# A change to a kernel

A Trainium2 kernel in raw Bass for eight cores. Each change is traced through the code before it is run; then its result is given, and at the end why.

## The inputs

From the reference program:

~~~python
kernel_name = 'mk_recurrent_d1_jaxref_1024_1fc029'
def setup_inputs(seed: int = 0):
    np.random.seed(seed)
    _w = jnp.asarray
    def _L0_attn_setup():
        import jax, jax.numpy as jnp
        import numpy as np
        import math
        D_MODEL = 1024
        NUM_HEADS = 16
        def alibi_slopes(num_heads):
            x = (2 ** 8) ** (1.0 / num_heads)
            return jnp.array([1.0 / x ** (i + 1) for i in range(num_heads)], dtype=jnp.float32)
        key = jax.random.key(seed)
        k1, k2 = jax.random.split(key)
        x = jax.random.normal(k1, (4, 2048, D_MODEL), dtype=jnp.float32)
        W_kqv = jax.random.normal(k2, (3 * D_MODEL, D_MODEL), dtype=jnp.float32) * (1.0 / math.sqrt(D_MODEL))
        return {'x': x, 'W_kqv': W_kqv}
    _L0_attn_in = _L0_attn_setup()
    def _L0_ffn_setup():
        import jax, jax.numpy as jnp
        import numpy as np
        B, S, DIM = (4, 4096, 1024)
        BASE_COUPLING = 0.1
        NUM_CYCLES = 3
        def _gelu(x):
            return jax.nn.gelu(x, approximate=False)
        def _coupling_net(h, w1, b1, w2, b2, w3, b3, w4, b4):
            h = _gelu(h @ w1 + b1)
            h = _gelu(h @ w2 + b2)
            h = _gelu(h @ w3 + b3)
            return jax.nn.sigmoid(h @ w4 + b4)
        def _global_net(h, w1, b1, w2, b2, w3, b3):
            h = _gelu(h @ w1 + b1)
            h = _gelu(h @ w2 + b2)
            return jax.nn.sigmoid(h @ w3 + b3)
        def _twist(x):
            o_r, o_i, p_r, p_i = jnp.split(x, 4, axis=-1)
            return jnp.concatenate([p_r, -p_i, -o_r, o_i], axis=-1)
        key = jax.random.key(seed)
        ks = jax.random.split(key, 9)
        d = DIM
        def w(k, fan_in, fan_out):
            return jax.random.normal(k, (fan_in, fan_out), dtype=jnp.float32) / np.sqrt(fan_in).astype(np.float32)
        inp = {'x': jax.random.normal(ks[0], (B, S, d), dtype=jnp.float32)}
        cn_dims = [(d, d), (d, d // 2), (d // 2, d // 4), (d // 4, 1)]
        for i, (a, b) in enumerate(cn_dims):
            inp[f'cn_w{i + 1}'] = w(ks[1 + i], a, b)
            inp[f'cn_b{i + 1}'] = jnp.zeros((b,), dtype=jnp.float32)
        gc_dims = [(d, d // 2), (d // 2, d // 4), (d // 4, 1)]
        for i, (a, b) in enumerate(gc_dims):
            inp[f'gc_w{i + 1}'] = w(ks[5 + i], a, b)
            inp[f'gc_b{i + 1}'] = jnp.zeros((b,), dtype=jnp.float32)
        inp['adaptive_range'] = jnp.full((1,), 0.2, dtype=jnp.float32)
        return inp
    _L0_ffn_in = _L0_ffn_setup()
    _d = {
        "L0_attn_x": _L0_attn_in["x"],
        "L0_attn_W_kqv": _L0_attn_in["W_kqv"],
        "L0_ffn_cn_w1": _L0_ffn_in["cn_w1"],
        "L0_ffn_cn_b1": _L0_ffn_in["cn_b1"],
        "L0_ffn_cn_w2": _L0_ffn_in["cn_w2"],
        "L0_ffn_cn_b2": _L0_ffn_in["cn_b2"],
        "L0_ffn_cn_w3": _L0_ffn_in["cn_w3"],
        "L0_ffn_cn_b3": _L0_ffn_in["cn_b3"],
        "L0_ffn_cn_w4": _L0_ffn_in["cn_w4"],
        "L0_ffn_cn_b4": _L0_ffn_in["cn_b4"],
        "L0_ffn_gc_w1": _L0_ffn_in["gc_w1"],
        "L0_ffn_gc_b1": _L0_ffn_in["gc_b1"],
        "L0_ffn_gc_w2": _L0_ffn_in["gc_w2"],
        "L0_ffn_gc_b2": _L0_ffn_in["gc_b2"],
        "L0_ffn_gc_w3": _L0_ffn_in["gc_w3"],
        "L0_ffn_gc_b3": _L0_ffn_in["gc_b3"],
        "L0_ffn_adaptive_range": _L0_ffn_in["adaptive_range"],
    }
    _x0 = _d["L0_attn_x"]
    _d["L0_attn_x"] = jax.random.normal(jax.random.fold_in(jax.random.key(seed), 1), (8, 4096, 1024), dtype=_x0.dtype)
    del _x0
    return _d
~~~

## The kernel

This version passes the check below. Parts that the changes do not touch are left out, as marked.

~~~python
import math
import numpy as np
import concourse.bass as bass
import concourse.mybir as mybir
from concourse.bass_utils import run_bass_kernel_spmd
F32 = mybir.dt.float32
BF16 = mybir.dt.bfloat16
AF = mybir.ActivationFunctionType
AOP = mybir.AluOpType
AX = mybir.AxisListType
S, D, H, HD = 4096, 1024, 16, 64
NT = S // 128
NF = D // 128
NC = S // 512
NP = H // 2
TE_ = 256
NE = S // TE_
EPS = 1e-5
MARGIN = 3.0
SKIP_T = 65.0
NCORES = 8
KIB = 1024
VW = 66
SLOPES = [2.0 ** (-(h + 1) / 2.0) for h in range(H)]
N0 = [max(0, math.ceil((S - 128 - SKIP_T / SLOPES[h]) / 128.0)) for h in range(H)]
N0P = [min(N0[2 * p], N0[2 * p + 1]) for p in range(NP)]
CH = list(range(NC - 1, -1, -1))
PARTNER = [4, 5, 6, 7, 0, 1, 2, 3]
NEG = (2, 3, 4, 5)
NEGSRC = (6, 0)
NXT, NXN, NPF, NPB, NST, NQL, NQR, NJN = 7, 8, 4, 6, 3, 3, 6, 3
LAG = 5
NORM_ACT = 4
FIRST = 3
WORDER = [5, 7, 1, 6, 0, 4, 2]
WSLOT = {5: 0, 7: 1, 6: 2, 1: 3, 0: 4, 4: 0, 2: 1}
SMALL = (0, 1, 2)
SBASE = {0: 0, 1: 2, 2: 5}
PAR = {5: 0, 7: 1, 6: 0, 4: 1}
BEFORE = {6: 5, 4: 7}
WHL_ORDER = [3, 5, 7, 1, 0, 2, 6, 4]
NETS = []
for _k in range(NE + 2):
    NETS += [x for x in ((_k, 1), (_k - 1, 2), (_k - 2, 3)) if 0 <= x[0] < NE]
NET = {x: i for i, x in enumerate(NETS)}
WIDE = [x for x in NETS if x[1] < 3]
WNO = {x: i for i, x in enumerate(WIDE)}
TOKS = [x for x in NETS if x[1] > 1]
TOK = {x: i for i, x in enumerate(TOKS)}
NN = len(NETS)
UVS = [(e, i) for e in range(NE) for i in range(8)]
UVN = {x: i for i, x in enumerate(UVS)}
EARLY_UV = 8
UVB = [n % 2 for n in range(EARLY_UV)] + [n % 3 for n in range(EARLY_UV, len(UVS))]
UVP = [max([m for m in range(n) if UVB[m] == UVB[n]], default=None) for n in range(len(UVS))]
G1 = ((0, 4), (4, 6), (6, 8))
OUT_DVE = ()
# ... lines 58 to 75 left out
class Plan:
    def __init__(self):
        self.pe, self.act, self.dve = [], [], []
        self.groups, self.slot, self.before = [], [], []
        self.jobs, self.steps = [], []
        self.job_first, self.job_last = {}, {}
        self.step_last, self.pair_last = {}, {}
        self.units, self.uidx = [], {}
        self.qring, self.pair_units = [], {}
        self.in_slot = {}
        self.n_av = 0
        self.outs, self.pending = [], []
        self.build()
    def k_units(self, p, c):
        return [("K", p, c), ("V", p, c)] if c >= N0P[p] // 4 else []
    def parts(self, u):
        if u[0] == "V":
            return 4 * u[2] + 4 - max(N0P[u[1]], 4 * u[2])
        return 4
    def flat(self, units):
        return [("U", u, i, self.parts(u)) for u in units for i in range(self.parts(u))]
    def note(self, u):
        self.uidx[u] = len(self.units)
        self.units.append(u)
        self.pair_units[u[1]] = self.uidx[u]
        if u[0] == "Q":
            self.qring.append(u)
    def emit(self, item):
        self.pe.append(item)
        if item[2] == item[3] - 1:
            self.note(item[1])
            self.dve.append(("U", item[1]))
    def step_groups(self, p, c):
        out = []
        for half in range(2):
            gs = split([(hh, nt) for hh in range(2) for nt in range(N0[2 * p + hh], NT)])
            out += [(p, c, half, blocks, i == 0, i == len(gs) - 1) for i, blocks in enumerate(gs)]
        return out
# ... lines 114 to 133 left out
    def job_groups(self, g):
        if g >= len(self.groups):
            return NT
        return len(self.step_groups(self.groups[g][0], 0)) // 2
# ... lines 138 to 156 left out
    def join(self, p, c):
        self.outs.append((p, c))
        self.pending += [("join", (p, c), i) for i in range(p == FIRST, 3)]
    def join_some(self, n):
        if self.job_groups(self.n_av) >= 4:
            self.dve += self.pending[:n]
            self.pending = self.pending[n:]
    def rounds(self, descs, todo):
        n = (len(descs) + 1) // 2
        need = {}
        for i, d in enumerate(descs):
            need.setdefault(("Q", d[0], d[1]), i // 2 - 2)
            for c in CH:
                for u in self.k_units(d[0], c):
                    need.setdefault(u, i // 2 - 2)
        due = [0] * n
        for i, item in enumerate(todo):
            r = max(0, min(n - 1, need.get(item[1], n - 1)))
            due[r] = max(due[r], i + 1)
        done = 0
        for r in range(n):
            for d in descs[2 * r:2 * r + 2]:
                g = self.score(d, self.turn % 3)
                self.act.append(("E", g))
                if g in self.late:
                    self.act.append(self.late[g])
                self.turn += 1
            want = max(len(todo) * (r + 1) // n, max(due[:r + 1]))
            self.values(len(self.groups) - LAG, todo[done:want])
            self.join_some(1)
            done = max(done, want)
    def clock_tasks(self, load_units, descs, drain_units):
        task = {}
        def add(name, engine, us, rank, *after):
            assert name not in task, name
            task[name] = (engine, us, rank, [a for a in after if a is not None])
        last = None
        extra = {1: [("w", 0)], 17: [("w1", 0)], 19: [("w1", 1)], 21: [("w1", 2)], 23: [("w1", 3)], 31: [("w2",), ("gw",)]}
        size = {"w": 6.0, "w1": 4.0, "w2": 10.0, "gw": 9.0}
        for li in range(NT):
            add(("x", li), "DMA", 2.1, 0, last, ("normed", li - NXT) if li >= NXT else None)
            last = ("x", li)
            for w in extra.get(li, ()):
                add(w, "DMA", size[w[0]], 0, last)
                last = w
        prev, bank = None, []
        for li in range(NT):
            s, k = li // 2, li // 4
            on_act, out_dve = li < NORM_ACT, li in OUT_DVE
            add(("stats", li), "DVE", 1.4, 3, ("x", li), ("stats", li - 1) if li else None,
                ("aggr", s - 2) if s >= 2 else None)
            if li % 2:
                add(("aggr", s), "DVE", 0.6, 2, ("stats", li), ("rstd", s - 2) if s >= 2 else None)
                add(("rstd", s), "POOL", 1.9, 0, ("aggr", s), ("normed", li - 2) if li >= 2 + NORM_ACT else None)
            add(("normed", li), "ACT" if on_act else "POOL", 1.2, 0, ("rstd", s),
                ("normed", li - 1) if li else None, ("T", li - NXN) if li >= NXN else None,
                ("G", (li - NXN) // 4) if li >= NXN else None)
            free = bank[-2] if len(bank) >= 2 else None
            add(("T", li), "PE", 0.56, 1, ("normed", li), prev, free)
            add(("T out", li), "DVE" if out_dve else "ACT", 1.15 if out_dve else 1.0, 0, ("T", li),
                ("T out", li - 1) if li else None)
            bank.append(("T out", li))
            prev = ("T", li)
            if li % 4 == 3:
                add(("G", k), "PE", 1.0, 3, prev, bank[-2])
                add(("G out", k), "DVE", 0.3, 1, ("G", k))
                bank.append(("G out", k))
                prev = ("G", k)
        part = None
        for n, u in enumerate(load_units):
            size = self.parts(u)
            for i in range(size):
                add(("U", u, i, size), "PE", 0.45, 4, part, ("T out", 4 * CH.index(u[2]) + 3), ("w", 0),
                    ("U out", load_units[n - 1]) if n and i == 0 else None)
                part = ("U", u, i, size)
            add(("U out", u), "DVE", 0.75, 1, part)
        job, steps = -1, 0
        for g, (p, c, half, blocks, is_first, is_last) in enumerate(descs):
            job += is_first
            keys = [("U out", u) for cc in CH for u in self.k_units(p, cc)]
            add(("S", g), "PE", 0.35, 2, ("S", g - 1) if g else None, ("E", g - 2) if g >= 2 else None,
                ("U out", ("Q", p, c)), *keys)
            add(("E", g), "ACT", 0.92, 1, ("S", g), ("E", g - 1) if g else None, ("AV", g - NPF) if g >= NPF else None)
            add(("AV", g), "PE", 0.4, 2, ("E", g), ("AV", g - 1) if g else None,
                ("A", job - 1) if is_first and job else None)
            if is_last:
                add(("A", job), "DVE", 0.45, 0, ("AV", g))
                if half == 1:
                    add(("O", (p, c)), "DVE", 1.2, 4, ("A", job), ("store", steps - NST) if steps >= NST else None)
                    add(("store", steps), "SP", 1.5, 0, ("O", (p, c)))
                    steps += 1
        done = len(descs) - 1
        units = load_units[-1]
        add(("global", 1), "PE", 1.9, 0, ("G out", NC - 1), ("gw",), ("U out", units))
        add(("global act", 1), "ACT", 1.0, 0, ("global", 1), ("E", done))
        add(("global", 2), "PE", 0.5, 0, ("global act", 1))
        add(("global act", 2), "ACT", 0.5, 0, ("global", 2))
        add(("global", 3), "PE", 0.2, 0, ("global act", 2))
        add(("global act", 3), "ACT", 0.3, 0, ("global", 3))
        add(("context",), "DVE", 0.5, 0, ("global act", 3))
        for e in range(NE):
            add(("negate", e), "DVE", 0.6, 2, ("T out", 2 * e + 1), ("negate", e - 1) if e else None,
                ("uv", UVN[(e - 2, 7)]) if e >= 2 else None)
        for n, (e, i) in enumerate(UVS):
            add(("uv", n), "PE", 1.71, 6 + e, ("uv", n - 1) if n else None,
                ("move", UVP[n]) if UVP[n] is not None else None,
                ("T out", NT - 1) if n < 2 else None, ("G out", NC - 1) if n < 2 else None,
                ("E", done) if UVB[n] == 2 else None,
                ("T out", 2 * e + 1), ("w1", i % 4), ("negate", e) if i >= 4 else None)
            add(("move", n), "ACT", 0.55, 2, ("uv", n), ("move", n - 1) if n else None,
                ("gelu1", NET[(e - 4, 3)], 2) if e >= 4 and i < 4 else None,
                ("pre3", e - 3, 1) if e >= 3 and i >= 4 else None, ("store", steps - 1) if (e, i) == (1, 4) else None)
        for n, (e, c) in enumerate(NETS):
            for j, (f0, f1) in enumerate(G1):
                if c == 1:
                    src = ("move", UVN[(e, (f1 - 1) // 2)])
# ... lines 273 to 277 left out
            for h in range(2):
                add(("layer2", n, h), "PE", 1.74, 5, ("gelu1", n, 2), ("w2",), ("E", done),
                    ("layer2", n, 0) if h else (("layer2", n - 1, 1) if n else None),
                    ("gelu2", n - 1, h) if n else None)
# ... lines 282 to 304 left out
        for e in range(NE):
# ... lines 306 to 311 left out
            add(("lin", e), "POOL", 11.0, 0, ("token", NET[(e, 2)]), ("lin", e - 1) if e else ("context",),
                ("scalars", e - 2) if e >= 2 else None, ("normed", NT - 1))
            add(("scalars", e), "DVE", 0.5, 2, ("lin", e), ("token", NET[(e, 3)]), ("gate in", 2 * e - 1) if e else None)
            for t in (2 * e, 2 * e + 1):
                add(("x again", t), "DMA", 3.0, 0, ("gate in", t - 2) if t >= 2 else ("normed", NT - 1),
                    ("x again", t - 1) if t else None)
                add(("gate in", t), "DVE", 2.65, 3, ("scalars", e), ("x again", t), ("gate in", t - 1) if t else None,
                    ("gate", t - 2) if t >= 2 else None)
                add(("tanh", t), "ACT", 1.05, 5, ("gate in", t), ("gate", t - 1) if t else None)
                add(("gate", t), "DVE", 1.25, 2, ("tanh", t))
        part = None
        for n, u in enumerate(drain_units):
            size = self.parts(u)
            for i in range(size):
                add(("U", u, i, size), "PE", 0.43 if u[0] != "V" else 0.49, 30, part, ("uv", len(UVS) - 1),
                    ("move", len(UVS) - 1 - (n + 1) % 2) if n < 2 else ("U out", drain_units[n - 2]) if i == 0 else None)
                part = ("U", u, i, size)
            add(("U out", u), "DVE" if u[0] == "V" else "ACT", 0.72 if u[0] == "V" else 0.6, 2, part)
        return task
    def in_time(self, task):
        free = {"DMA": 5.0, "DVE": 0.0, "ACT": 3.0, "PE": 0.0, "POOL": 0.0, "SP": 0.0}
        end, out = {}, []
        waits = {name: len(t[3]) for name, t in task.items()}
        users = {}
        for name, t in task.items():
            for a in t[3]:
                users.setdefault(a, []).append(name)
        ready = {k: [] for k in free}
        for name, n in waits.items():
            if n == 0:
                ready[task[name][0]].append((0.0, task[name][2], name))
        while True:
            best = None
            for engine, names in ready.items():
                for at, rank, name in names:
                    key = (max(free[engine], at), rank)
                    if best is None or key < best[0]:
                        best = (key, engine, (at, rank, name))
            if best is None:
                break
            (start, _), engine, item = best
            ready[engine].remove(item)
            name = item[2]
            end[name] = start + task[name][1]
            free[engine] = end[name]
            out.append((start, engine, name))
            for u in users.get(name, ()):
                waits[u] -= 1
                if waits[u] == 0:
                    at = max(end[a] for a in task[u][3]) + 0.15
                    ready[task[u][0]].append((at, task[u][2], u))
        assert len(out) == len(task), [n for n in task if n not in end][:5]
        return out
    def build(self):
        load_units = []
        for c in CH:
            load_units += self.k_units(FIRST, c) + [("Q", FIRST, c)]
        descs = [d for c in CH for d in self.step_groups(FIRST, c)]
        drain_units = [u for c in CH for u in self.k_units(5, c)] + [("Q", 5, c) for c in CH[:3]]
        self.clock = order = self.in_time(self.clock_tasks(load_units, descs, drain_units))
        self.late = {}
        self.sp = []
        for start, engine, name in sorted(order, key=lambda x: x[0]):
            kind = name[0]
            if kind == "S":
                self.score(descs[name[1]], 1 + name[1] % 2)
            elif engine == "PE":
                self.pe.append(name)
                self.n_av += kind == "AV"
                if kind == "U" and name[2] == name[3] - 1:
                    self.note(name[1])
            elif engine == "ACT":
                if kind == "tanh" and name[1] >= 2 * NE - 2:
                    self.late[len(descs) + (6, 11)[name[1] % 2]] = name
                else:
                    self.act.append(name if kind != "U out" else ("U", name[1]))
            elif engine == "DVE":
                self.dve.append(name if kind != "U out" else ("U", name[1]))
            elif kind in ("x", "store"):
# ... lines 391 to 394 left out
        self.pending = [("gate in", a, 0), ("gate in", a, 1), ("gate in", b, 0), ("gate in", b, 1)] + late[2:]
        self.ngl, self.njl, self.nsl, self.nul = len(descs), len(self.jobs), len(self.steps), len(load_units)
        self.nud = self.nul + len(drain_units)
        self.turn = 0
        kv = [[u for c in CH for u in self.k_units(p, c)] for p in range(NP)]
        descs, fill = [], [("Q", 5, CH[3])]
        for i, c in enumerate(CH):
            descs += self.step_groups(5, c)
            fill += kv[7][2 * i:2 * i + 2]
            if i + 4 < NC:
                fill.append(("Q", 5, CH[i + 4]))
        self.rounds(descs, self.flat(fill + kv[1] + [("Q", 7, CH[0]), ("Q", 1, CH[0])]))
        descs, fill = [], []
        for i, c in enumerate(CH):
            for p in (7, 1):
                descs += self.step_groups(p, c)
            if i + 1 < NC:
                fill += [("Q", p, CH[i + 1]) for p in (7, 1)]
            fill += kv[6][2 * i:2 * i + 2]
        self.rounds(descs, self.flat(fill + kv[0] + [("Q", 6, CH[0]), ("Q", 0, CH[0])]))
        descs, fill, more = [], [], kv[4] + kv[2]
        for i, c in enumerate(CH):
            for p in (6, 0):
                descs += self.step_groups(p, c)
            if i + 1 < NC:
                fill += [("Q", p, CH[i + 1]) for p in (6, 0)]
            fill += more[len(more) * i // NC:len(more) * (i + 1) // NC]
        self.rounds(descs, self.flat(fill + [("Q", p, CH[0]) for p in (4, 2)]))
        descs, fill = [], []
        for i, c in enumerate(CH):
            for p in (4, 2):
                descs += self.step_groups(p, c)
# ... lines 427 to 431 left out
PLAN = Plan()
def build_program():
    nc = bass.Bass("TRN2", target_bir_lowering=False, dynamic_dma_scratch_size=8192)
    def inp(name, shape, dtype=F32):
        return nc.dram_tensor(name, shape, dtype, kind="ExternalInput").ap()
# ... lines 437 to 449 left out
    out_h = nc.dram_tensor("out", [S, D], F32, kind="ExternalOutput").ap()
    s_s = nc.dram_tensor("s_s", [S, 128], F32, kind="Internal").ap()
    g_s = nc.dram_tensor("g_s", [S, D], F32, kind="Internal").ap()
    def small(name, shape, dtype=F32):
        return nc.alloc_sbuf_tensor(name, shape, dtype).ap()
# ... lines 455 to 482 left out
    TOP = nc.sbuf_usable_end
    def at(name, shape, dtype, off_kib):
        off = int(off_kib * KIB)
        size = shape[1] * (4 if dtype == F32 else 2)
        assert A0 + off + size <= TOP, (name, A0, off, size, TOP)
        return nc.alloc_sbuf_tensor_at(name, shape, dtype, offset=A0 + off).ap()
    XB = at("XB", [128, NF * S], BF16, 0)
    WT = at("WT", [128, NT * H], F32, 207.5)
    WHL = at("WHL", [128, NT * H * 2], BF16, 209.5)
# ... lines 492 to 494 left out
    XNEG = [at(f"XNEG{i}", [128, 4 * TE_], BF16, 74.5 + 2 * i) for i in range(2)]
    W1 = at("W1", [128, NF * D], BF16, 78.5)
    U = [at(f"U{i}", [128, NF * TE_], F32, 94.5 + 8 * i) for i in range(4)]
    V = [at(f"V{i}", [128, NF * TE_], F32, 126.5 + 8 * i) for i in range(3)]
    GW1 = at("GW1", [128, NF * 512], BF16, 150.5)
    PRE = at("PRE", [128, NF * TE_], F32, 158.5)
# ... lines 501 to 508 left out
    XF = [at(f"XF{i}", [128, D], F32, 187.5 + 4 * i) for i in range(2)]
    Y = [at(f"Y{i}", [128, D], F32, 195.5 + 4 * i) for i in range(2)]
    TY = at("TY", [128, D], F32, 203.5)
    GW3 = at("GW3", [128, 2 * 128], BF16, 211.5)
    XT = [at(f"XT{i}", [128, D], F32, 187.5 + 4 * i if i < 5 else 142.5 + 4 * (i - 5)) for i in range(NXT)]
    XN = [at(f"XN{i}", [128, D], BF16, 110.5 + 2 * i) for i in range(NXN)]
    WPF = at("WPF", [128, NF * 384], BF16, 174.5)
    PBF = [at(f"PBF{i}", [128, 1024], BF16, 158.5 + 2 * i) for i in range(NPF)]
    AVSF = [at(f"AVSF{i}", [128, 8 * VW], F32, 180.5 + 2.0625 * i) for i in range(2)]
    SSTF = [at(f"SSTF{i}", [128, 512], F32, 134.5 + 2 * i) for i in range(NST)]
    KTF = at("KTF", [128, 9 * 128], BF16, 166.5)
    QRF = [at(f"QRF{i}", [128, 512], BF16, 168.75 + i) for i in range(NQL)]
    VBF = at("VBF", [128, 9 * 2 * VW], BF16, 172)
    KT = [at(f"KT{i}", [128, S], BF16, (74.5, 158.5)[i]) for i in range(2)]
    VB = [at(f"VB{i}", [128, NT * 2 * VW], BF16, (82.5, 166.5)[i]) for i in range(2)]
    QR = [at(f"QR{i}", [128, 512], BF16, 90.75 + i if i < 3 else 70 + i - 3) for i in range(NQR)]
    WP = [at(f"WP{i}", [128, NF * 384], BF16, (150.5, 134.5, 121.5, 127.5, 140.5)[i]) for i in range(5)]
    PB = [at(f"PB{i}", [128, 1024], BF16, 94.5 + 2 * i) for i in range(NPB)]
    AVS = [at(f"AVS{i}", [128, 8 * VW], F32, 106.5 + 2.0625 * i) for i in range(3)]
    SST = [at(f"SST{i}", [128, 512], F32, 112.75 + 2 * i) for i in range(NST)]
    KTS = at("KTS", [128, 10 * 128], BF16, 64)
    VBS = at("VBS", [128, 10 * 2 * VW], BF16, 66.5)
    XJ = [at(f"XJ{i}", [128, 512], F32, 187.5 + 2 * i) for i in range(NJN)]
    GJ = [at(f"GJ{i}", [128, 512], F32, 193.5 + 2 * i) for i in range(NJN)]
    PS = nc.alloc_psum_tensor("PS", [128, 8 * 512], F32).ap()
    BANK = [PS[:, 512 * i:512 * (i + 1)] for i in range(8)]
    TE, VE, SE, SY, GP = nc.tensor, nc.vector, nc.scalar, nc.sync, nc.gpsimd
    def sem(name):
        return nc.alloc_semaphore(name)
# ... lines 538 to 567 left out
    G, P = PLAN.groups, PLAN
    NUV = len(UVS)
    step_no = {x: i for i, x in enumerate(P.steps)}
    whl_no = {p: i for i, p in enumerate(WHL_ORDER)}
    out_no = {x: i for i, x in enumerate(P.outs)}
    def pos(c):
        return CH.index(c)
    def tile_of(li):
        return 4 * CH[li // 4] + li % 4
    def cols(e):
        return 128 * tile_of(2 * e)
    def normed(eng, li):
        eng.wait_ge(aNorm, min(li + 1, NORM_ACT))
        if li >= NORM_ACT:
            eng.wait_ge(gNorm, li - NORM_ACT + 1)
    def transposed(eng, li):
        on_dve = sum(1 for x in OUT_DVE if x <= li)
        if li + 1 > on_dve:
            eng.wait_ge(aT, li + 1 - on_dve)
        if on_dve:
            eng.wait_ge(vT, on_dve)
    def load_no(p):
        return 1 + sum(1 for w in WORDER[:WORDER.index(p)] if WSLOT[w] == WSLOT[p])
    def q_at(p, c):
        i = P.qring.index(("Q", p, c))
        return QRF[i % NQL] if p == FIRST else QR[(i - NC) % NQR]
    def q_before(p, c):
        i = P.qring.index(("Q", p, c)) - (NQL if p == FIRST else NQR)
        return P.qring[i] if i >= (0 if p == FIRST else NC) else None
    def k_at(p, n0, n1):
        if p == FIRST:
            return KTF[:, (n0 - N0P[p]) * 128:(n1 - N0P[p]) * 128]
        if p in SMALL:
            return KTS[:, (SBASE[p] + n0 - N0P[p]) * 128:(SBASE[p] + n1 - N0P[p]) * 128]
        return KT[PAR[p]][:, n0 * 128:n1 * 128]
    def v_at(p, n0, n1):
        if p == FIRST:
            return vbf[:, n0 - N0P[p]:n1 - N0P[p]]
        if p in SMALL:
            return vbs[:, SBASE[p] + n0 - N0P[p]:SBASE[p] + n1 - N0P[p]]
        return vbv[PAR[p]][:, n0:n1]
    def w_at(p):
        return (WPF if p == FIRST else WP[WSLOT[p]]).rearrange("p (f j) -> p f j", j=384)
    def unit_bank(u):
        i = P.uidx[u]
        return BANK[(i - P.nul) % 2] if P.nul <= i < P.nud else BANK[7]
    def tg_bank(n):
        return BANK[n % 2]
    def probs(g):
        return PBF[g % NPF] if g < P.ngl else PB[(g - P.ngl) % NPB]
    def joined(i):
        return sum(48 if P.outs[m][0] == FIRST else 32 for m in range(i % NJN, i + 1, NJN))
    def unit_out(eng, n):
        on_act = sum(1 for u in P.units[P.nul:min(n + 1, P.nud)] if u[0] != "V")
        if n + 1 > on_act:
            eng.wait_ge(vU, n + 1 - on_act)
        if on_act:
            eng.wait_ge(aU, on_act)
    def toks_before(n):
        return sum(1 for x in TOKS if NET[x] < n)
    def zcol(e, cyc):
        return 8 * (e % 4) + 2 * (cyc - 1)
    xbv = XB.rearrange("p (f t) -> p f t", t=S)
    vbv = [VB[i].rearrange("p (n h d) -> p n h d", n=NT, h=2) for i in range(2)]
    vbs = VBS.rearrange("p (n h d) -> p n h d", n=10, h=2)
    vbf = VBF.rearrange("p (n h d) -> p n h d", n=9, h=2)
    def sp_program():
        SY.dma_start(out=identb[:], in_=identb_h[:]).then_inc(sConst, 16)
        SY.dma_start(out=biases[:], in_=bias_h[:]).then_inc(sConst, 16)
        def load_x(li):
            if li == 4:
                SY.dma_start(out=WT[:], in_=wtab_h[:]).then_inc(sTab, 16)
                SY.dma_start(out=WHL[:], in_=whl_h[:]).then_inc(sTab, 16)
            if li >= NXT:
                normed(SY, li - NXT)
            t = tile_of(li)
            SY.dma_start(out=XT[li % NXT][:], in_=x_h[t * 128:(t + 1) * 128, :]).then_inc(sX[li % NXT], 16)
        def store_first(i):
            c = P.steps[i][1]
            SY.wait_ge(vO, i + 1)
            SY.dma_start(out=s_s[c * 512:(c + 1) * 512, :].rearrange("(j q) f -> q j f", q=128),
                         in_=SSTF[i % NST].rearrange("p (j f) -> p j f", f=128)).then_inc(sSF[i % NST], 16)
# ... lines 650 to 656 left out
        def load_again(t):
            r = tile_of(t) * 128
            SY.dma_start(out=XF[t % 2][:], in_=x_h[r:r + 128, :]).then_inc(sXF[t % 2], 16)
# ... lines 660 to 671 left out
        def piece(dram, p, c):
            return dram[c * 512:(c + 1) * 512, p * 128:(p + 1) * 128].rearrange("(j q) f -> q j f", q=128)
        def load_join(i):
            p, c = P.outs[i]
            k = i % NJN
            SY.dma_start(out=XJ[k].rearrange("p (j f) -> p j f", f=128), in_=piece(x_h, p, c)).then_inc(sJ[k], 16)
            SY.dma_start(out=GJ[k].rearrange("p (j f) -> p j f", f=128), in_=piece(g_s, p, c)).then_inc(sJ[k], 16)
            if p == FIRST:
                if i >= NST:
                    SY.wait_ge(sSO[i % NST], 16 * (i // NST))
                SY.dma_start(out=SST[k].rearrange("p (j f) -> p j f", f=128),
                             in_=piece(s_s, 0, c)).then_inc(sJ[k], 16)
        for i in range(NJN):
            load_join(i)
        for i, (p, c) in enumerate(P.outs):
            SY.wait_ge(vO, P.nsl + i + 1)
            SY.dma_start(out=piece(out_h, p, c),
# ... lines 689 to 693 left out
    def gp_program():
# ... lines 695 to 698 left out
        def weights(p):
            GP.dma_start(out=WP[WSLOT[p]][:], in_=wp_h[p]).then_inc(sWP[WSLOT[p]], 16)
        def denominators(q):
            h = 2 * q
            GP.tensor_copy(
                out=v_at(q, N0P[q], NT)[:, :, :, 64:66],
                in_=WHL.rearrange("p (n h d) -> p n h d", n=NT, h=H)[:, N0P[q]:NT, h:h + 2, :],
            ).then_inc(gWhl, 1)
        def layer1_piece(i):
            GP.dma_start(out=W1[:, i * 2048:(i + 1) * 2048],
                         in_=w1_h[:, i * 2048:(i + 1) * 2048]).then_inc(sW1[i], 16)
# ... lines 710 to 723 left out
        GP.wait_ge(sX[1], 16)
        GP.dma_start(out=WPF[:], in_=wp_h[FIRST]).then_inc(sWPF, 16)
        GP.wait_ge(sConst, 32)
        GP.wait_ge(gInit, 1)
        for s in range(NT // 2):
            rstd(s)
            if 2 * s < NORM_ACT:
                GP.tensor_copy(out=lnz[:, s:s + 1], in_=nmr[:, 2 * s:2 * s + 1]).then_inc(gRstd, 1)
            else:
                for li in (2 * s, 2 * s + 1):
                    if li >= NXN:
                        GP.wait_ge(tT, li - NXN + 1)
                        GP.wait_ge(tG, (li - NXN) // 4 + 1)
                    GP.tensor_scalar(out=XN[li % NXN][:], in0=XT[li % NXT][:], scalar1=rcol[:, li:li + 1],
                                     scalar2=nmr[:, li:li + 1], op0=AOP.mult, op1=AOP.add).then_inc(gNorm, 1)
            if s == 2:
                GP.wait_ge(sTab, 32)
                denominators(FIRST)
            if 8 <= s < 12:
                layer1_piece(s - 8)
        GP.dma_start(out=GW1[:], in_=gw1_h[:]).then_inc(sGW, 16)
        GP.dma_start(out=GW2[:], in_=gw2_h[:]).then_inc(sGW, 16)
        GP.dma_start(out=GW3[:], in_=gw3_h[:]).then_inc(sGW, 16)
        GP.dma_start(out=W2[:], in_=w2_h[:]).then_inc(sWF, 16)
        GP.dma_start(out=W3[:], in_=w3_h[:]).then_inc(sWF, 16)
        GP.dma_start(out=W4[:], in_=w4_h[:]).then_inc(sWF, 16)
        GP.wait_ge(tGF, 1)
        weights(5)
        steps = 0
        GP.wait_ge(vGF, 2)
        for e in range(NE):
            if e == NE - 1:
                GP.wait_ge(tUV, NUV)
                denominators(5)
                GP.wait_ge(vPre3, 2 * (NE - 3) + 2)
                weights(7)
            c12 = cpl[:, 0:4]
            a2, b2, s2, d2, m2 = [cpl[:, 4 + 2 * j:6 + 2 * j] for j in range(5)]
# ... lines 762 to 802 left out
        GP.wait_ge(aH1, NF * NN)
        for i, p in enumerate((1, 6, 0)):
            GP.wait_ge(tS, P.ngl + 48 * (i + 1))
            weights(p)
# ... lines 807 to 814 left out
    def pe_program():
# ... lines 816 to 818 left out
        after = {}
        def bank_of_tg():
            if n_tg >= 2 and after[n_tg - 2][0] == "T":
                transposed(TE, after[n_tg - 2][1])
            elif n_tg >= 2:
                TE.wait_ge(vGs, after[n_tg - 2][1] + 1)
            return tg_bank(n_tg)
        def transpose(li):
            bankb = bank_of_tg().bitcast(BF16)
            normed(TE, li)
            for f in range(NF):
                i = TE.transpose(bankb[:, f * 128:(f + 1) * 128], XN[li % NXN][:, f * 128:(f + 1) * 128], identb[:])
            i.then_inc(tT, 1)
        def context_sum(k):
            bank = bank_of_tg()
            for f in range(NF):
                for j in range(4):
                    i = TE.matmul(bank[:, f:f + 1], XN[(4 * k + j) % NXN][:, f * 128:(f + 1) * 128], onesb[:],
                                  start=(j == 0), stop=(j == 3))
            i.then_inc(tG, 1)
        def project(u, part, n_part):
            what, p, c = u
            w = w_at(p)
            bank = unit_bank(u)
            if part == 0:
                n = P.uidx[u]
                if P.nul <= n < P.nul + 2:
                    TE.wait_ge(aUV, NUV - 1 + n - P.nul)
                elif P.nul <= n < P.nud:
                    unit_out(TE, n - 2)
                elif n >= 1:
                    unit_out(TE, n - 1)
                if p == FIRST:
                    TE.wait_ge(sWPF, 16)
                else:
                    TE.wait_ge(sWP[WSLOT[p]], 16 * load_no(p))
                transposed(TE, 4 * pos(c) + 3)
            n0 = max(N0P[p], 4 * c)
            if what == "V":
                nt = n0 + part
                for f in range(NF):
                    i = TE.matmul(bank[:, (nt % 4) * 128:(nt % 4 + 1) * 128],
                                  XB[:, f * S + nt * 128:f * S + (nt + 1) * 128], w[:, f, 256:384],
                                  start=(f == 0), stop=(f == NF - 1))
            else:
                t0 = n0 * 128 if what == "K" else c * 512
                t1 = (c + 1) * 512
                o = 0 if what == "K" else 128
                for f in (2 * part, 2 * part + 1):
                    i = TE.matmul(bank[:, t0 - c * 512:512], w[:, f, o:o + 128], XB[:, f * S + t0:f * S + t1],
                                  start=(f == 0), stop=(f == NF - 1))
            if part == n_part - 1:
                i.then_inc(tU, 1)
        def scores(g):
            p, c, half, blocks, job, is_first, is_last = G[g]
            if is_first and half == 0:
                unit_out(TE, max(P.uidx[("Q", p, c)], max(P.uidx[u] for cc in CH for u in P.k_units(p, cc))))
            if g == P.ngl:
                TE.wait_ge(aUV, NUV)
# ... lines 878 to 880 left out
                TE.wait_ge(aTok, len(TOKS))
                unit_out(TE, P.nud - 1)
            if P.before[g] is not None:
                TE.wait_ge(aE, P.before[g] + 1)
# ... lines 885 to 891 left out
        def values(g):
# ... lines 893 to 898 left out
            opened = not is_first
            for n, (hh, nt, b) in enumerate(blocks):
                for j in range(2):
                    i = TE.matmul(BANK[6][:, (2 * j + hh) * VW:(2 * j + hh + 1) * VW],
                                  probs(g)[:, b * 256 + j * 128:b * 256 + (j + 1) * 128],
                                  v_at(p, nt, nt + 1)[:, 0, hh, :],
                                  start=not opened, stop=(is_last and n == len(blocks) - 1),
                                  skip_group_check=True)
                    opened = True
# ... lines 908 to 948 left out
        def layer3(n):
            if n >= 1:
                TE.wait_ge(aH3, n)
            TE.wait_ge(aH2, 2 * n + 2)
            for f3 in range(2):
                for f in range(4):
                    x = TE.matmul(BANK[5][:, f3 * TE_:(f3 + 1) * TE_],
                                  W3[:, f * 256 + f3 * 128:f * 256 + (f3 + 1) * 128],
                                  H2[n % 2][:, f * TE_:(f + 1) * TE_], start=(f == 0), stop=(f == 3))
            x.then_inc(tH3, 1)
# ... lines 959 to 1026 left out
    def act_program():
# ... lines 1028 to 1030 left out
        def norm(li):
            SE.wait_ge(gRstd, li // 2 + 1)
            SE.activation(out=XN[li % NXN][:], in_=XT[li % NXT][:], func=AF.Identity,
                          bias=nmr[:, li:li + 1], scale=rcol[:, li:li + 1]).then_inc(aNorm, 1)
        def transpose_out(li):
            t = tile_of(li)
            SE.wait_ge(tT, li + 1)
            SE.copy(out=xbv[:, :, t * 128:(t + 1) * 128],
                    in_=tg_bank(li + li // 4).bitcast(BF16).rearrange("p (f t) -> p f t", t=128)).then_inc(aT, 1)
        def exponentials(g):
            lo = min(b for _, _, b in G[g][3])
            hi = 1 + max(b for _, _, b in G[g][3])
            SE.wait_ge(tS, g + 1)
            if NPF <= g < P.ngl:
                SE.wait_ge(tAV, g - NPF + 1)
            elif g >= P.ngl + NPB:
                SE.wait_ge(tAV, g - NPB + 1)
            SE.activation(out=probs(g)[:, 256 * lo:256 * hi],
                          in_=PS[:, 1024 * P.slot[g] + 256 * lo:1024 * P.slot[g] + 256 * hi],
                          func=AF.Exp, bias=-MARGIN, scale=1.0 / 32.0).then_inc(aE, 1)
        def evacuate(u):
            what, p, c = u
            n0 = max(N0P[p], 4 * c)
            SE.wait_ge(tUV, NUV)
            SE.wait_ge(tU, P.uidx[u] + 1)
            if what == "Q":
                SE.copy(out=q_at(p, c), in_=unit_bank(u)).then_inc(aU, 1)
            else:
                SE.copy(out=k_at(p, n0, 4 * c + 4), in_=unit_bank(u)[:, (n0 % 4) * 128:512]).then_inc(aU, 1)
        def move(n):
            e, i = UVS[n]
            SE.wait_ge(tUV, n + 1)
            if i == 4 and e >= 3:
                SE.wait_ge(vPre3, 2 * (e - 3) + 2)
            if (e, i) == (1, 4):
                for k in range(NST):
                    SE.wait_ge(sSF[k], 16 * len(range(k, P.nsl, NST)))
            dst = U[e % 4] if i < 4 else V[e % 3]
            SE.copy(out=dst[:, (i % 4) * 2 * TE_:(i % 4 + 1) * 2 * TE_], in_=BANK[UVB[n]]).then_inc(aUV, 1)
        def gelu1(n, j):
            e, cyc = NETS[n]
# ... lines 1072 to 1087 left out
        def gelu2(n, i):
            if n == 0 and i == 0:
                SE.wait_ge(tU, P.nul)
            if n >= 2 and i == 0:
                SE.wait_ge(tH3, n - 1)
            SE.wait_ge(tH2, 2 * n + i + 1)
            for q in range(2):
                f = 2 * i + q
                x = SE.activation(out=H2[n % 2][:, f * TE_:(f + 1) * TE_],
                                  in_=BANK[3 + i][:, q * TE_:(q + 1) * TE_],
                                  func=AF.Gelu, bias=b2c[:, f:f + 1])
            x.then_inc(aH2, 1)
        def gelu3(n):
            SE.wait_ge(tH3, n + 1)
            if n >= 2:
                SE.wait_ge(tZ, n - 1)
            for f in range(2):
                x = SE.activation(out=H3[n % 2][:, f * TE_:(f + 1) * TE_],
                                  in_=BANK[5][:, f * TE_:(f + 1) * TE_], func=AF.Gelu, bias=b3c[:, f:f + 1])
            x.then_inc(aH3, 1)
# ... lines 1108 to 1150 left out
        def tanh_y(t):
            SE.wait_ge(vY, t + 1)
            if t >= 1:
                SE.wait_ge(vG, t)
            SE.activation(out=TY[:], in_=Y[t % 2][:], func=AF.Tanh, scale=0.5).then_inc(aTY, 1)
# ... lines 1156 to 1182 left out
    def dve_program():
# ... lines 1184 to 1188 left out
        def stats(li):
            st = stat[:, 24 * (li // 2 % 2) + 12 * (li % 2):24 * (li // 2 % 2) + 12 * (li % 2) + 12]
            VE.wait_ge(sX[li % NXT], 16 * (li // NXT + 1))
            VE.bn_stats(st[:, 0:6], XT[li % NXT][:, 0:512])
            VE.bn_stats(st[:, 6:12], XT[li % NXT][:, 512:1024])
        def aggregate(s):
            st = stat[:, 24 * (s % 2):24 * (s % 2) + 24]
            if s >= 2:
                VE.wait_ge(gPow, 3 * (s - 2) + 1)
            VE.drain()
            for j in range(2):
                x = VE.bn_aggr(mvs[:, 4 * (s % 2) + 2 * j:4 * (s % 2) + 2 * j + 2], st[:, 12 * j:12 * j + 12])
            x.then_inc(vStat, 1)
        def context_out(k):
            VE.wait_ge(tG, k + 1)
            VE.tensor_tensor(out=gct[:], in0=gct[:], in1=tg_bank(5 * k + 4)[:, 0:NF], op=AOP.add).then_inc(vGs, 1)
            VE.drain()
            if k == NC - 1:
                VE.tensor_scalar(out=gctb[:], in0=gct[:], scalar1=1.0 / S, scalar2=None,
                                 op0=AOP.mult).then_inc(vGct, 1)
        def transpose_out(li):
            t = tile_of(li)
            VE.wait_ge(tT, li + 1)
            VE.tensor_copy(out=xbv[:, :, t * 128:(t + 1) * 128],
                           in_=tg_bank(li + li // 4).bitcast(BF16).rearrange("p (f t) -> p f t", t=128)).then_inc(vT, 1)
        def evacuate(u):
# ... lines 1215 to 1225 left out
            if what == "Q":
                old = q_before(p, c)
                if old is not None:
                    VE.wait_ge(tS, P.step_last[old[1:]] + 1)
                VE.tensor_copy(out=q_at(p, c), in_=bank).then_inc(vU, 1)
            elif what == "K":
# ... lines 1232 to 1240 left out
        def attention_room():
            VE.wait_ge(aH1, NF * NN)
            VE.wait_ge(tH2, 2 * NN)
            VE.wait_ge(tH3, NN)
        def sums(i):
            return AVSF[i % 2] if i < P.nsl else AVS[(i - P.nsl) % 3]
        def value_sums(job):
            p, c, half = P.jobs[job]
            if job == P.njl:
                attention_room()
            VE.wait_ge(tAV, P.job_last[job] + 1)
            VE.tensor_copy(out=sums(step_no[(p, c)])[:, half * 4 * VW:(half + 1) * 4 * VW],
                           in_=BANK[6][:, 0:4 * VW]).then_inc(vA, 1)
        def reciprocals(acc):
            dn, rd = den[:, 0:8], den[:, 8:16]
            VE.drain()
            VE.tensor_tensor(out=dn, in0=acc[:, :, 64], in1=acc[:, :, 65], op=AOP.add)
            VE.drain()
            VE.reciprocal(out=rd, in_=dn)
            VE.drain()
            return rd.unsqueeze(2).to_broadcast([128, 8, 64])
        def keep_out(i):
            acc = sums(i).rearrange("p (m d) -> p m d", d=VW)
            rd = reciprocals(acc)
            if i >= NST:
                VE.wait_ge(sSF[i % NST], 16 * (i // NST))
            VE.tensor_tensor(out=SSTF[i % NST].rearrange("p (m d) -> p m d", d=64), in0=acc[:, :, 0:64],
                             in1=rd, op=AOP.mult).then_inc(vO, 1)
        def join_out(p, c, part):
            i = out_no[(p, c)]
            k = i % NST
# ... lines 1272 to 1285 left out
        def negate(e):
            transposed(VE, 2 * e + 1)
            if e >= 2:
                VE.wait_ge(tUV, UVN[(e - 2, 7)] + 1)
            for j, f in enumerate(NEGSRC):
                x = VE.tensor_scalar(out=XNEG[e % 2][:, 2 * j * TE_:2 * (j + 1) * TE_].rearrange("p (f t) -> p f t", t=TE_),
                                     in0=xbv[:, f:f + 2, cols(e):cols(e) + TE_], scalar1=-1.0, scalar2=None, op0=AOP.mult)
            x.then_inc(vNeg, 1)
        def context_scalars():
            VE.wait_ge(aGF, 3)
            VE.drain()
            VE.scalar_tensor_tensor(out=cab[:, 2:3], in0=thg[:], scalar=0.7, in1=arc, op0=AOP.mult, op1=AOP.mult)
            VE.drain()
            VE.tensor_scalar(out=cab[:, 1:2], in0=cab[:, 2:3], scalar1=1.0, scalar2=0.1, op0=AOP.mult,
                             op1=AOP.add).then_inc(vGF, 1)
            VE.drain()
        def bc(row):
            return row.unsqueeze(1).to_broadcast([128, 4, TE_])
        def wide(t, i):
            return t[:, i * 4 * TE_:(i + 1) * 4 * TE_].rearrange("p (f t) -> p f t", t=TE_)
        def mix(w):
# ... lines 1307 to 1312 left out
            else:
# ... lines 1314 to 1320 left out
                VE.drain()
        def pre2(e, part):
            if part == 0:
                VE.wait_ge(aUV, UVN[(e, 7)] + 1)
                if e == 0:
                    VE.wait_ge(tAV, P.ngl)
                else:
                    VE.wait_ge(aH1, NF * NET[(e - 1, 2)] + NF)
                for i in range(2):
                    VE.tensor_tensor(out=wide(PRE, i), in0=wide(V[e % 3], i), in1=bc(C1[e % 2]), op=AOP.mult)
                VE.drain()
            VE.tensor_tensor(out=wide(PRE, part), in0=wide(PRE, part), in1=wide(U[e % 4], part),
                             op=AOP.add).then_inc(vPre2, 1)
        def pre3(e, i):
            VE.wait_ge(aH1, NF * NET[(e, 1)] + NF)
            u, v = wide(U[e % 4], i), wide(V[e % 3], i)
            VE.tensor_tensor(out=u, in0=u, in1=bc(A2), op=AOP.mult)
            VE.tensor_tensor(out=v, in0=v, in1=bc(B2), op=AOP.mult)
            VE.drain()
            VE.tensor_tensor(out=u, in0=u, in1=v, op=AOP.add).then_inc(vPre3, 1)
        def gate_scalars(e):
            VE.wait_ge(gLin, e + 1)
            VE.wait_ge(aTok, TOK[(e, 3)] + 1)
            VE.drain()
            z = lin[:, 20 * (e % 2):20 * (e % 2) + 20].rearrange("p (s q k) -> p s q k", s=2, k=2)
            for k in range(2):
                x = VE.scalar_tensor_tensor(out=fin[:, 5 * k:5 * k + 5], in0=z[:, 1, :, k],
                                            scalar=tz3[:, 2 * (e % 2) + k:2 * (e % 2) + k + 1], in1=z[:, 0, :, k],
                                            op0=AOP.mult, op1=AOP.add)
            x.then_inc(vFin, 1)
            VE.drain()
        def gate_in(t, part):
            k = t % 2
            f4, f5, f6, f7, f8 = [fin[:, 5 * k + j:5 * k + j + 1] for j in range(5)]
# ... lines 1355 to 1370 left out
        def gate(t):
            VE.wait_ge(aTY, t + 1)
            VE.scalar_tensor_tensor(out=Y[t % 2][:], in0=TY[:], scalar=1.0, in1=Y[t % 2][:],
                                    op0=AOP.add, op1=AOP.mult).then_inc(vG, 1)
# ... lines 1375 to 1419 left out
    def rows(w, n):
        w = np.asarray(w, dtype=np.float32)
        return np.ascontiguousarray(w.reshape(n, 128, -1).transpose(1, 0, 2).reshape(128, -1))
    def col(b, n):
        return np.asarray(b, dtype=np.float32).reshape(n, 128).T
# ... lines 1425 to 1460 left out
def kernel(**inputs):
    in_maps = _make_host_inputs(inputs)
    nc = build_program()
    res = run_bass_kernel_spmd(nc, in_maps, core_ids=list(range(NCORES)))
    out = np.stack([res.results[b]["out"] for b in range(NCORES)], axis=0)
    return out.astype(np.float32)
~~~

## The check

Each version is built for the chip and then run in the instruction-level simulator with its race detector on. The run must end, and the outputs must be finite and agree with the reference within bounds. A version can fail by a data race, a semaphore race, a deadlock, NaN or inf, wrong values, a read of memory that it has not written, or a refusal by the build. The simulator fills memory that was never written with NaN and refuses most reads of bytes that still belong to an earlier tile.

## Change 1, to the kernel above

~~~diff
--- before.py
+++ after.py
@@ -191,7 +191,7 @@
             assert name not in task, name
             task[name] = (engine, us, rank, [a for a in after if a is not None])
         last = None
-        extra = {1: [("w", 0)], 17: [("w1", 0)], 19: [("w1", 1)], 21: [("w1", 2)], 23: [("w1", 3)], 31: [("w2",), ("gw",)]}
+        extra = {1: [("w", 0)], 31: [("w1", 0), ("w1", 1), ("w1", 2), ("w1", 3), ("gw",), ("w2",)]}
         size = {"w": 6.0, "w1": 4.0, "w2": 10.0, "gw": 9.0}
         for li in range(NT):
             add(("x", li), "DMA", 2.1, 0, last, ("normed", li - NXT) if li >= NXT else None)
@@ -227,7 +227,7 @@
             size = self.parts(u)
             for i in range(size):
                 add(("U", u, i, size), "PE", 0.45, 4, part, ("T out", 4 * CH.index(u[2]) + 3), ("w", 0),
-                    ("U out", load_units[n - 1]) if n and i == 0 else None)
+                    ("U out", load_units[n - (2 if n < self.n_early else 1)]) if n >= 1 + (n < self.n_early) and i == 0 else None)
                 part = ("U", u, i, size)
             add(("U out", u), "DVE", 0.75, 1, part)
         job, steps = -1, 0
@@ -366,6 +366,7 @@
         load_units = []
         for c in CH:
             load_units += self.k_units(FIRST, c) + [("Q", FIRST, c)]
+        self.n_early = 1 + max(i for i, u in enumerate(load_units) if u[0] != "Q")
         descs = [d for c in CH for d in self.step_groups(FIRST, c)]
         drain_units = [u for c in CH for u in self.k_units(5, c)] + [("Q", 5, c) for c in CH[:3]]
         self.clock = order = self.in_time(self.clock_tasks(load_units, descs, drain_units))
@@ -610,6 +611,8 @@
         return (WPF if p == FIRST else WP[WSLOT[p]]).rearrange("p (f j) -> p f j", j=384)
     def unit_bank(u):
         i = P.uidx[u]
+        if i < P.n_early:
+            return BANK[(7, 5)[i % 2]]
         return BANK[(i - P.nul) % 2] if P.nul <= i < P.nud else BANK[7]
     def tg_bank(n):
         return BANK[n % 2]
@@ -739,8 +742,8 @@
             if s == 2:
                 GP.wait_ge(sTab, 32)
                 denominators(FIRST)
-            if 8 <= s < 12:
-                layer1_piece(s - 8)
+            if 12 <= s < 16:
+                layer1_piece(s - 12)
         GP.dma_start(out=GW1[:], in_=gw1_h[:]).then_inc(sGW, 16)
         GP.dma_start(out=GW2[:], in_=gw2_h[:]).then_inc(sGW, 16)
         GP.dma_start(out=GW3[:], in_=gw3_h[:]).then_inc(sGW, 16)
@@ -846,8 +849,10 @@
                     TE.wait_ge(aUV, NUV - 1 + n - P.nul)
                 elif P.nul <= n < P.nud:
                     unit_out(TE, n - 2)
-                elif n >= 1:
+                elif n >= P.n_early:
                     unit_out(TE, n - 1)
+                elif n >= 2:
+                    unit_out(TE, n - 2)
                 if p == FIRST:
                     TE.wait_ge(sWPF, 16)
                 else:
~~~

### Trace

1. The diff, hunk by hunk.
 - `extra`: in the planning model, the four W1 loads and gw, w2 now follow x tile 31, with gw before w2.
 - `clock_tasks`, U task: the bank-free dependency becomes two units back for n < `n_early`.
 - `build`: defines `self.n_early` from `load_units`.
 - `unit_bank`: early units alternate BANK[7] and BANK[5].
 - `gp_program`: the W1 pieces go out at s = 12..15 instead of 8..11 (W1, `sW1[i]`).
 - `project`: waits `unit_out(TE, n - 1)` for n >= `n_early`, `unit_out(TE, n - 2)` for 2 <= n < `n_early`.

2. Value of `n_early`. FIRST = 3 gives heads 6 and 7, with slopes 2^-3.5 = 0.0884 and 2^-4 = 0.0625. N0[6] = ceil((3968 - 735.4)/128) = 26 and N0[7] = ceil((3968 - 1040)/128) = 23, so N0P[3] = 23. `k_units` returns units for c >= 23 // 4 = 5. `load_units` is then K7 V7 Q7 K6 V6 Q6 K5 V5 Q5 Q4 Q3 Q2 Q1 Q0: 14 units. The last non-Q index is 7, so `n_early` = 8. It is set before `clock_tasks` is called and stays on PLAN, so `P.n_early` exists in `build_program`.

3. Model dependency. For n = 0 and n = 1 the test `n >= 1 + (n < self.n_early)` reads 0 >= 2 and 1 >= 2: no dependency. n = 2 depends on U out 0, n = 7 on U out 5, n = 8 on U out 7 (the test reads 8 >= 1), n = 13 on U out 12. No negative index is formed.

4. Bank reuse on the chip side. Units 0..7 take banks 7,5,7,5,7,5,7,5; unit 8 takes BANK[7].
 - n = 0 and 1: no wait, and the banks are fresh and distinct.
 - n = 2: `unit_out(TE, 0)`. `P.units[P.nul:min(1, P.nud)]` is units[14:1], empty, so the wait is vU >= 1, the evacuation of K7 from bank 7.
 - n = 3: vU >= 2, V7 out of bank 5. n = 7: vU >= 6, Q6 (unit 5) out of bank 5.
 - n = 8: 8 >= 8, so vU >= 8. Unit 6, the last user of bank 7, is included.
 - n = 14, 15 match the earlier `P.nul` branch as before; n >= `P.nud` takes `n - 1` as before.
 Each new write is ordered after the last read of its bank.

5. Does vU count units in uidx order when two can be pending? PE runs the parts in one chain through `part`, so `note` numbers the units in load order. On DVE, "U out" n becomes ready before n + 1, since n + 1's last part ends later. The key is (max(free, at), rank) with equal ranks, and a strict `<` keeps the earlier list entry. So DVE carries them in order, and the Trainium skill's PSUM page calls the VectorE queue strict FIFO. vU = k therefore means the first k units. The head of `evacuate` is partly left out; the ACT twin waits `tU >= uidx + 1`.

6. Who else uses BANK[5] in this window? `layer3` writes it. Load-phase scores use slot `1 + name[1] % 2`, and `exponentials` reads `PS[:, 1024 * P.slot[g] + ...]`; slot 2 is columns 2048..3071, banks 4 and 5. Could a score overwrite V5 or an earlier unit? In the model, every ("S", g) lists all the K and V "U out" tasks. On chip, g = 0 has `is_first and half == 0` and waits `unit_out(TE, max(2, 7))`, that is vU >= 8. All eight early evacuations are then complete, and later scores follow on the same PE queue. Both users are closed by that wait, since layer 3 depends on E done through layer 2 in the model. Transposes and context sums use `tg_bank`, banks 0 and 1. AV uses bank 6, after scores. The uv units use banks 0..2.

7. A bank conflict between engines: DVE reads bank 5 while PE writes bank 7, or the reverse. These are different banks, and the skill's PSUM page makes a collision per bank and quadrant, so none arises. `start` clears has_written over the accessed bank only; K accumulates over four parts in its own bank, and V's column blocks complete one at a time. Interleaved transposes go to banks 0 and 1. Numbers are unaffected.

8. Other resources of the early units. Q7 and Q6 use QRF[0] and QRF[1]; `q_before` gives a negative index, hence None. K and V write disjoint parts of KTF and VBF. Q5 (third) needs no old slot; Q4 (index 9 in units, third after the first in the ring) waits for Q7's step, and is outside the early range. DVE gains no wait on something behind it.

9. W1 pieces. NT // 2 = 16, so s = 12, 13, 14, 15 issue pieces 0..3, covering 4 × 2048 = 8192 columns. Each increments its own `sW1[i]` once. W1 lies at 78.5 to 94.5 KiB; the printed early tenants XT, XN, WPF, PBF, KTF, SSTF lie outside it. KT[0] and VB[0] overlap it, but their first use is pair 5, the drain, modelled after the last uv. Could uv read W1 before it lands? The wait in `uv_unit` is left out and untouched by the diff; the model has ("w1", i % 4). The issue does not depend on PE uv work: Pool reaches s = 15 by waits on norms, transposes and context sums.

10. Deadlock from the new PE/ACT/DVE order. The orders come from a list simulation that respects the dependencies; the changed waits of step 4 equal the changed edges of step 3. Each uv still follows its later W1 in the plan, and its readers follow it. PE could stall on W1 only if Pool waited for something after uv; before the pieces, Pool waits `tT` and `tG`, whose tasks precede T out 31, on which uv 0 depends. No cycle forms. The model order gw then w2 now matches Pool's printed issue order.

11. Weighing. No fault follows from the printed lines. The riskiest new access is the early use of BANK[5] beside slot-2 scores, closed by `unit_out` in `scores` at g = 0 (vU >= 8), with reuse closed by `unit_out(TE, n - 2)`. What remains is that the regenerated order may expose an unmodelled dependency in left-out lines. The forecast is a pass.

Verdict before the run: it passes the check (chance of passing: 87 in 100).

### Result

The version deadlocked.

~~~text
DeadlockException: Deadlock detected!
simulate(): machine quiescent with 5 timeline(s) still parked — deadlock:
  Core 0: DVE waits for PE, PE waits for DVE.
  Core 0: DVE is stuck at I-28662 (EventSemaphore, just before kernel.py:1235): tS (Sem144) is 39 and must be >= 40. PE I-2743 (Matmult, kernel.py:892) would add 1, but comes 12 instructions after I-2731, where PE is stuck; 984 more instructions would add to it.
  Core 0: PE is stuck at I-2731 (EventSemaphore, just before kernel.py:907): vA (Sem147) is 8 and must be >= 9. DVE I-28665 (TensorCopy, kernel.py:1257) would add 1, but comes 3 instructions after I-28662, where DVE is stuck; 119 more instructions would add to it.
  Core 0: SP is stuck at I-235 (EventSemaphore, just before kernel.py:651): vO (Sem149) is 4 and must be >= 5. DVE I-28674 (TensorTensor, kernel.py:1272) would add 1, but comes 12 instructions after I-28662, where DVE is stuck; 67 more instructions would add to it.
  Core 0: PL is stuck at I-877 (EventSemaphore, just before kernel.py:703): tGF (Sem152) is 0 and must be >= 1. PE I-2778 (Matmult, kernel.py:991) would add 1, but comes 47 instructions after I-2731, where PE is stuck; 2 more instructions would add to it.
  Core 0: ACT is stuck at I-23752 (EventSemaphore, just before kernel.py:1053): tS (Sem144) is 39 and must be >= 40. PE I-2743 (Matmult, kernel.py:892) would add 1, but comes 12 instructions after I-2731, where PE is stuck; 984 more instructions would add to it.
~~~

## Trying a fix

DVE stops in `evacuate`, before the Q copy, on tS >= 40. Eight groups make a step of pair 3, so group 39 ends step 4 and `q_before` returned Q3: the copy is Q0's, ring index 7, into `QRF[1]`. PE stops in `values` on vA >= 9, the sums of job 8, before opening job 9. Those sums come 3 DVE instructions after the stuck wait, and the score that lifts tS to 40 comes 12 PE instructions later. In `clock_tasks` the load "U out" task names only `part`, never the old tenant's last score. Change 1's new `extra` and U edges regenerated the order and exposed this. The plan needs that score as a dependency for ring indices 3 to 7; the chip's wait is needed and stays. Drain Q units have no old tenant.

~~~diff
--- before.py
+++ after.py
@@ -230,5 +230,7 @@
                     ("U out", load_units[n - (2 if n < self.n_early else 1)]) if n >= 1 + (n < self.n_early) and i == 0 else None)
                 part = ("U", u, i, size)
-            add(("U out", u), "DVE", 0.75, 1, part)
+            turn = CH.index(u[2])
+            old = max(g for g, d in enumerate(descs) if d[1] == CH[turn - NQL]) if u[0] == "Q" and turn >= NQL else None
+            add(("U out", u), "DVE", 0.75, 1, part, ("S", old) if old is not None else None)
         job, steps = -1, 0
         for g, (p, c, half, blocks, is_first, is_last) in enumerate(descs):
~~~

The planned copies of Q4 to Q0 now follow scores 7, 15, 23, 31 and 39, so Q0's copy can enter the DVE list only when those waits can be met in the planned PE order. The edges point from earlier steps to later Q units, so the model stays free of cycles. No buffer or count changes. The risk is another unmodelled wait in left-out lines, since the order is regenerated once more; it weighs moderately. Chance of passing: 82 in 100.

The patched version passed the check.

The pass shows that the ring wait's edge was what this plan lacked, though not on a chip, where it was not run. The patch cures the fault: each edge states an order that `evacuate` already demands, so no order is added to what the program requires, and both banks and the later W1 loads stay. No run tested the early banks or the later W1 loads alone, and waits in left-out lines are not shown to have edges.

## Why change 1 failed

A wait that an engine executes should be covered by an edge, or a chain of edges, of the model that orders the in-order queues; without one, a change in the timing of the plan can let it close a cycle. `q_at` gives `QRF[i % NQL]`, a ring of three, and `evacuate` waits for the old tenant's last score, but the model let a Q copy follow its matmuls alone. Before the change nothing but the timing of the plan kept each copy behind the sums that the PE queue waits for ahead of this score. A chip's in-order queues would hang too.

The trace in hindsight. Step 10 went wrong: "The orders come from a list simulation that respects the dependencies; the changed waits of step 4 equal the changed edges of step 3." It compared only changed waits and took for granted that every other emitted wait had an edge. Its "No cycle forms" is false.

Step 8 met the deciding wait, noted that Q4 waits for Q7's step, and dismissed it as outside the early range. Its "DVE gains no wait on something behind it" is false: a regenerated plan can move a later Q copy on the DVE ahead of an `("A", job)` task that the PE queue waits for ahead of that score.

Step 11 looked for an unmodelled dependency only in left-out lines, although the wait and the "U out" task of this one are both printed. The message bears out step 9 on Pool, which had left the loop and was parked on the `tGF` wait before the load of `weights(5)`. Step 4's count of vU holds.

To carry over. When a change retimes a model that fixes in-order engine queues, match every wait the emitted instructions make, ring-slot reuse included, with an edge or a chain of edges in the model, and not only the waits the change edits.
